# A change to a kernel

A Trainium2 kernel in Tile for eight cores. Each change is traced through the code before it is run; then its result is given, and at the end why.

## The reference

~~~python
import numpy as np
import jax
import jax.numpy as jnp
def _softmax(x, axis=-1):
    return jax.nn.softmax(x, axis=axis)
def _gelu(x):
    return jax.nn.gelu(x, approximate=True)
def _silu(x):
    return jax.nn.silu(x)
def _sigmoid(x):
    return jax.nn.sigmoid(x)
def _layernorm(x, axis=-1, eps=1e-05):
    m = jnp.mean(x, axis=axis, keepdims=True)
    v = jnp.var(x, axis=axis, keepdims=True)
    return (x - m) / jnp.sqrt(v + eps)
def _scatter_add(tgt, idx, src, axis=0):
    return tgt.at[idx].add(src)
def _segment_sum(src, seg, n):
    return jax.ops.segment_sum(src, seg, n)
kernel_name = 'mk_rec_standalone_d1_rec_r8_4ff927'
def setup_float32(seed: int=0):
    np.random.seed(seed)
    _w = jnp.asarray
    def _rec_inputs():
        import jax
        import jax.numpy as jnp
        _rk = jax.random.key(0)
        r_feature_emb = -0.000611745 + 1.00059 * jax.random.normal(jax.random.fold_in(_rk, 1), (512, 39, 64), jnp.float32)
        return r_feature_emb
    r_feature_emb = _rec_inputs()
    def _L0_rec_setup():
        import jax, jax.numpy as jnp
        import numpy as np
        B, F, D = (1024, 39, 64)
        UNITS = [64, 64, 64]
        key = jax.random.key(0)
        ks = jax.random.split(key, 16)
        inp = {'feature_emb': jax.random.normal(ks[0], (B, F, D), dtype=jnp.float32)}
        for i in range(3):
            inp[f'gw{i + 1}'] = jax.random.normal(ks[1 + i], (D, D), dtype=jnp.float32) * (1.0 / np.sqrt(D))
            inp[f'gb{i + 1}'] = jnp.zeros((D,), dtype=jnp.float32)
        m_prev = F
        for i, u in enumerate(UNITS):
            fan_in = F * m_prev
            inp[f'cw{i + 1}'] = jax.random.normal(ks[5 + i], (u, F, m_prev), dtype=jnp.float32) * (1.0 / np.sqrt(fan_in))
            inp[f'cb{i + 1}'] = jnp.zeros((u,), dtype=jnp.float32)
            m_prev = u
        inp['fcW'] = jax.random.normal(ks[9], (1, sum(UNITS)), dtype=jnp.float32) * (1.0 / np.sqrt(sum(UNITS)))
        inp['fcb'] = jnp.zeros((1,), dtype=jnp.float32)
        return inp
    _L0_rec_all = _L0_rec_setup()
    _L0_rec_in = {k: v for k, v in _L0_rec_all.items() if k in ('gw1', 'gb1', 'gw2', 'gb2', 'gw3', 'gb3', 'cw1', 'cb1', 'cw2', 'cb2', 'cw3', 'cb3', 'fcW', 'fcb')}
    del _L0_rec_all
    return {'r_feature_emb': r_feature_emb, 'L0_rec_gw1': _L0_rec_in['gw1'], 'L0_rec_gb1': _L0_rec_in['gb1'], 'L0_rec_gw2': _L0_rec_in['gw2'], 'L0_rec_gb2': _L0_rec_in['gb2'], 'L0_rec_gw3': _L0_rec_in['gw3'], 'L0_rec_gb3': _L0_rec_in['gb3'], 'L0_rec_cw1': _L0_rec_in['cw1'], 'L0_rec_cb1': _L0_rec_in['cb1'], 'L0_rec_cw2': _L0_rec_in['cw2'], 'L0_rec_cb2': _L0_rec_in['cb2'], 'L0_rec_cw3': _L0_rec_in['cw3'], 'L0_rec_cb3': _L0_rec_in['cb3'], 'L0_rec_fcW': _L0_rec_in['fcW'], 'L0_rec_fcb': _L0_rec_in['fcb']}
def reference_float32(r_feature_emb, L0_rec_gw1, L0_rec_gb1, L0_rec_gw2, L0_rec_gb2, L0_rec_gw3, L0_rec_gb3, L0_rec_cw1, L0_rec_cb1, L0_rec_cw2, L0_rec_cb2, L0_rec_cw3, L0_rec_cb3, L0_rec_fcW, L0_rec_fcb):
    import jax
    import jax.numpy as jnp
    def _L0_rec_ref(feature_emb, gw1, gb1, gw2, gb2, gw3, gb3, cw1, cb1, cw2, cb2, cw3, cb3, fcW, fcb):
        import jax, jax.numpy as jnp
        import numpy as np
        B, F, D = (1024, 39, 64)
        UNITS = [64, 64, 64]
        X0 = feature_emb
        X = X0
        layers = [(gw1, gb1, cw1, cb1), (gw2, gb2, cw2, cb2), (gw3, gb3, cw3, cb3)]
        pools = []
        for gw, gb, cw, cb in layers:
            H = jnp.einsum('bhd,de->bhe', X0, gw) + gb
            Xn = jnp.einsum('bhd,bmd,ohm->bod', H, X, cw) + cb[None, :, None]
            pools.append(Xn.sum(axis=-1))
            X = Xn
        rep = jnp.concatenate(pools, axis=-1)
        return rep @ fcW.T + fcb
    y = _L0_rec_ref(r_feature_emb, L0_rec_gw1, L0_rec_gb1, L0_rec_gw2, L0_rec_gb2, L0_rec_gw3, L0_rec_gb3, L0_rec_cw1, L0_rec_cb1, L0_rec_cw2, L0_rec_cb2, L0_rec_cw3, L0_rec_cb3, L0_rec_fcW, L0_rec_fcb)
    return y
_drawn_inputs = setup_float32
def setup_float32(seed=0):
    import zlib
    import numpy as np
    out = dict(_drawn_inputs(seed))
    spreads = {'L0_rec_gb1': (0.0, 0.1),
     'L0_rec_gb2': (0.0, 0.1),
     'L0_rec_gb3': (0.0, 0.1),
     'L0_rec_cb1': (0.0, 0.1),
     'L0_rec_cb2': (0.0, 0.1),
     'L0_rec_cb3': (0.0, 0.1)}
    factors = {}
    for name, (base, spread) in spreads.items():
        noise = np.random.default_rng([zlib.crc32(name.encode()), seed]).standard_normal(out[name].shape)
        drawn = base * np.exp(spread * noise) if base else spread * noise
        out[name] = jnp.asarray(drawn.astype(out[name].dtype))
    for name, factor in factors.items():
        out[name] = (out[name] * factor).astype(out[name].dtype)
    return out
def setup_inputs():
    return {k: jnp.asarray(v).astype(jnp.bfloat16) for k, v in setup_float32(0).items()}
def reference(**inputs):
    out = reference_float32(**{k: v.astype(jnp.float32) for k, v in inputs.items()})
    return jax.tree.map(lambda v: v.astype(jnp.bfloat16), out)
~~~

## The kernel

This version passes the check below. Parts that the changes do not touch are left out, as marked.

~~~python
from contextlib import ExitStack
import concourse.bass as bass
import concourse.tile as tile
from concourse import mybir
from concourse.masks import make_identity
BF = mybir.dt.bfloat16
F32 = mybir.dt.float32
AF = mybir.ActivationFunctionType
ALU = mybir.AluOpType
NT = 32
CT = 8
# ... lines 12 to 21 stand in the diff
class Plan:
    LAT = 0.12
    START = {"POOL": 0.58, "DVE": 0.19, "SP": 0.12}
    def __init__(self, slots):
        self.tasks = []
        self.by = {}
        self.slots = {k: list(range(n)) for k, n in slots.items()}
        self.users = {}
        self.kind = {}
        self.where = {}
    def add(self, name, eng, dur, deps=(), fn=None, key=0.0, alloc=(), uses=(), nbytes=None, alts=None):
        t = dict(alts=alts or {}, eng0=eng, name=name, eng=eng, dur=dur, deps=list(deps), fn=fn, key=key, alloc=list(alloc), nbytes=nbytes,
                 uses=list(uses), seq=len(self.tasks))
        assert name not in self.by, name
        self.tasks.append(t)
        self.by[name] = t
        for kind, buf in t["alloc"]:
            self.kind[buf] = kind
            self.users.setdefault(buf, set()).add(name)
        for buf in t["uses"]:
            self.users.setdefault(buf, set()).add(name)
    def run(self):
        fin, queues, free = {}, {}, dict(self.START)
# ... lines 45 to 56 left out
        while pending:
# ... lines 58 to 62 left out
            for e in list(queues):
# ... lines 64 to 67 left out
                for entry in q:
                    _, _, dur, t = entry
# ... lines 70 to 78 left out
                    for kind, _ in t["alloc"]:
                        need[kind] = need.get(kind, 0) + 1
                    if any(len(self.slots[k]) < n for k, n in need.items()):
                        continue
                    for kind, buf in t["alloc"]:
                        self.where[buf] = self.slots[kind].pop(0)
                    end = now + dur
                    t["eng"], t["dur"] = e, dur
# ... lines 87 to 93 stand in the diff
                        f = end + self.LAT
                    fin[t["name"]] = f
                    for buf in {b for _, b in t["alloc"]} | set(t["uses"]):
                        left[buf].discard(t["name"])
                        if not left[buf]:
                            last = max(fin[n] for n in self.users[buf])
                            release.append((last, self.kind[buf], self.where[buf]))
                            nxt.append(last)
# ... lines 102 to 117 left out
        for _, t in self.order:
            if t["fn"] is not None:
                t["fn"](t["eng"]) if t["alts"] else t["fn"]()
def kernel(tc, ins, outs):
    nc = tc.nc
    x = ins["r_feature_emb"]
    gw = [ins[f"L0_rec_gw{i}"] for i in (1, 2, 3)]
    gb = [ins[f"L0_rec_gb{i}"] for i in (1, 2, 3)]
    cw = [ins[f"L0_rec_cw{i}"] for i in (1, 2, 3)]
    cb = [ins[f"L0_rec_cb{i}"] for i in (1, 2, 3)]
    fcW, fcb = ins["L0_rec_fcW"], ins["L0_rec_fcb"]
    out = outs[0]
    with ExitStack() as es:
        es.enter_context(nc.allow_non_contiguous_dma(reason="small strided loads"))
        const = es.enter_context(tc.sbuf_pool(name="const", bufs=1))
# ... lines 133 to 181 stand in the diff
            return pools[P.kind[buf]][P.where[buf]]
        def PSV(buf, parts, shape, dt):
            t = small[:, 200:512] if P.kind[buf] == "Q" else banks[P.kind[buf]][P.where[buf]]
            n = 1
            for d in shape:
                n *= d
            v = t[0:parts, :] if dt == F32 else t[0:parts, :].bitcast(dt)
            v = v[:, 0:n]
            if len(shape) == 2:
                v = v.rearrange("p (a b) -> p a b", b=shape[1])
            return v
        def copy(eng, dst, src):
            (nc.scalar.copy if eng == "ACT" else nc.vector.tensor_copy)(dst, src)
# ... lines 195 to 309 stand in the diff
                nc.tensor.matmul(ps[:, q:q + 1], lhsT=cw3s[:, 2 * q:2 * q + 2, :].rearrange("p a b -> p (a b)"), rhs=fcs[:, 2:3], start=True, stop=True)
            nc.tensor.matmul(ps[0:64, 19:20], lhsT=cw3s[:, 38, :], rhs=fcs[:, 2:3], start=True, stop=True)
        def f_w3t():
            ps = PSV("w3p", 128, [20], F32)
            v = w3t[:].rearrange("p (q a) -> p q a", a=2)
# ... lines 315 to 343 stand in the diff
        def f_wcs():
            nc.scalar.copy(wc[:], small[0:40, 128:129])
# ... lines 346 to 353 stand in the diff
                nc.tensor.transpose(ps[:, t, :], B(src)[:, t, :], ident[:])
        gwd = lambda i: [f"wg{i}"]
        for c in range(NCH):
            g, q = c // 2 * 2, c % 2
            for i in (2, 1) if (1, c) in DMAH else (2,):
                k = (-5.95, -5.94, 1.1, 1.2)[c] + (0.05 if i == 1 else 0)
                hr, xh, b, hb = f"hr{i}{c}", f"xh{i}{c}", f"hw{i}{c}", f"hq{i}{c}"
                P.add(f"hqp{i}{c}", "PE", 0.2, [f"xc{c}"] + gwd(i), lambda i=i, c=c, hb=hb: f_hps(hb, i, c), k, [("Q", hb)])
                def f_hq(e, i=i, hb=hb, xh=xh):
                    dst, src = B(xh)[:, :, 0:39], PSV(hb, 128, [CT, 39], F32)
                    if e == "ACT":
                        nc.scalar.activation(dst, src, AF.Identity, bias=gbs[i][:])
                    else:
                        nc.vector.tensor_scalar(dst, src, gbs[i][:], None, ALU.add)
                P.add(f"hqe{i}{c}", "ACT", 0.45, [f"hqp{i}{c}", "mset3"], f_hq, -4, [("xh", xh)], uses=[hb], alts={"DVE": (0.45, 50)})
                P.add(f"hwp{i}{c}", "PE", 0.57, [f"hqe{i}{c}", "ident"], lambda b=b, xh=xh: f_hrow(b, xh), -4, [("S", b)], uses=[xh])
                def f_e(e, i=i, c=c, b=b, hr=hr):
                    copy(e, XM(1, c)[0:40, :] if i == 2 else B(hr)[:], PSV(b, 40, [CN], BF))
                P.add(f"h{i}e{c}", "ACT", 0.92, [f"hwp{i}{c}"], f_e, -4, [("hr", hr)] if i == 1 else [], uses=[b], alts={"DVE": (0.6, 50)})
                if i == 2:
# ... lines 374 to 423 stand in the diff
            h = HOP(c, 2) if (l, c) in DMAH else B(f"hsb{s}")[:]
            (nc.gpsimd if e == "POOL" else nc.vector).tensor_tensor(out=B(f"pp{s}{kg}")[:], in0=h, in1=XR(l, c)[:, kg, :], op=ALU.mult)
        todo = {}
        started = set()
        def f_C(s, items):
            l = STEPS[s][0]
            acc = PSV(f"acc{s}", 128, [CT, 64], F32)
# ... lines 431 to 439 stand in the diff
            copy(e, B(f"X1_{c}")[:], PSV(f"acc{s}", 128, [CT, 64], F32))
        def f_g(c):
            for t in range(CT):
                nc.tensor.matmul(small[:, c * CT + t:c * CT + t + 1], lhsT=XM(1, c)[0:40, t * 128:(t + 1) * 128],
                                 rhs=wc[:], start=True, stop=True)
        def f_pf(s, c):
            z = PSV(f"acc{s}", 128, [CT, 64], F32) if c == NCH - 1 else B(f"zs{c}")[:]
            nc.vector.tensor_tensor(out=B(f"pf{c}")[:], in0=z, in1=B(f"X1_{c}")[:], op=ALU.mult)
        def f_zs(s, c):
            nc.scalar.copy(B(f"zs{c}")[:], PSV(f"acc{s}", 128, [CT, 64], F32))
        def f_cs(c):
# ... lines 451 to 486 stand in the diff
                    n4 = 4 - k0
                    items = []
                    if k0:
                        if not dm:
                            P.add(f"hsb{s}", "ACT", 0.92, [f"T{s}2"], lambda s=s: f_hsb(s), s - 1.8, [("hsb", f"hsb{s}")], uses=[f"T{s}2"])
# ... lines 492 to 510 stand in the diff
            else:
                P.add(f"g{c}", "PE", 0.26, [f"h2e{c}", "wcs"], lambda c=c: f_g(c), s + 0.1)
                if c < NCH - 1:
                    P.add(f"zs{c}", "ACT", 0.5, cds, lambda s=s, c=c: f_zs(s, c), s, [("zs", f"zs{c}")], uses=[f"acc{s}"])
                    P.add(f"pf{c}", "DVE", 0.34, [f"zs{c}", f"X1_{c}"], lambda s=s, c=c: f_pf(s, c), s + 0.9, [("pf", f"pf{c}")], uses=[f"zs{c}", f"X1_{c}"])
                else:
                    P.add(f"pf{c}", "DVE", 0.63, cds + [f"X1_{c}"], lambda s=s, c=c: f_pf(s, c), s, [("pf", f"pf{c}")], uses=[f"acc{s}", f"X1_{c}"])
                P.add(f"cs{c}", "PE", 0.2, [f"pf{c}", "mset4"], lambda c=c: f_cs(c), s + 0.5, uses=[f"pf{c}"])
# ... lines 519 to 537 left out
        with tc.collective(replica_groups=[list(range(8))], shared_outs=[every[:]], sems=1) as cc:
            (recv,) = cc.sems
            cc.remote_dma_broadcast_einops(every[:], mine[:], remote_sem=recv, repeat="R p f -> S p R f")
            cc.wait_inc(recv, 16, acquire=[every[:]])
        nc.sync.dma_start(out=out[:, :].rearrange("n a -> (n a)").unsqueeze(0), in_=every[:].rearrange("p r f -> p (r f)"))
~~~

## The check

Each version is built for the chip and then run in the instruction-level simulator with its race detector on. The run must end, and the outputs must be finite and agree with the reference within bounds. A version can fail by a data race, a semaphore race, a deadlock, NaN or inf, wrong values, a read of memory that it has not written, or a refusal by the build. The simulator fills memory that was never written with NaN and refuses most reads of bytes that still belong to an earlier tile. Tile gives a tile its slot at its first write; tiles of one tag take their slots in the order in which the code first writes them, while other ready work may be reordered; a deadlock over slots is found when the kernel is built.

## Change 1, to the kernel above

~~~diff
--- before.py
+++ after.py
@@ -12,10 +12,10 @@
 NCH = NT // CT
 CN = CT * 128
 ROW = 39 * 64
-WARM = 40
+WARM = 20
 STEPS = [(0, 0, 4), (0, 1, 4), (0, 2, 4), (0, 3, 4), (1, 0, 4), (1, 1, 4), (1, 2, 4), (1, 3, 4)]
 NS = len(STEPS)
-DMAH = {(1, 0), (1, 1), (1, 2), (1, 3)}
+DMAH = {(1, 1), (1, 2), (1, 3)}
 SOF = {(l, c): s for s, (l, c, _) in enumerate(STEPS)}
 def input_shard_spec():
     return {"r_feature_emb": (("core_a", "core_b", "hbm"), None, None)}
@@ -87,7 +87,7 @@
                     free[e] = end
                     if t["nbytes"] is not None:
                         x0 = max(end + (0.65 if e == "SP" else 1.1), dma_free)
-                        dma_free = x0 + t["nbytes"] / 360e3
+                        dma_free = x0 + t["nbytes"] / 331e3
                         f = dma_free + 0.95
                         ring[e].append(f)
                     else:
@@ -133,49 +133,50 @@
         dram = es.enter_context(tc.tile_pool(name="dram", bufs=1, space=bass.MemoryType.DRAM))
         psp = es.enter_context(tc.psum_pool(name="psp", bufs=1))
         es.enter_context(tc.manual_schedule())
-        NB = dict(T=3, S=1, H=1, Q=1, acc=2, hp=4, hp2=2, hr=2, xh=2, pr=4, prs=5, pp=6, hsb=2, x1s=4, zs=2, pf=2)
+        NB = dict(T=3, S=1, H=1, Q=1, acc=2, hp=2, hr=2, xh=2, pr=4, pl=4, pp=6, hsb=2, x1s=4, zs=2, pf=2)
         P = Plan(NB)
         wg = [const.tile([128, 128], BF, name=f"wg{i}") for i in range(3)]
         gbs = [const.tile([128, 1], BF, name=f"gbs{i}") for i in range(3)]
         cw1s = const.tile([64, 39, 39], BF, name="cw1s")
-        cw1p = const.tile([64, 13, 120], BF, name="cw1p")
+        cw1p = const.tile([64, 14, 128], BF, name="cw1p")
         cw2s = const.tile([64, 39, 64], BF, name="cw2s")
         cw3s = const.tile([64, 39, 64], BF, name="cw3s")
-        cw2p = const.tile([64, 13, 120], BF, name="cw2p")
+        cw2p = const.tile([64, 14, 128], BF, name="cw2p")
         fcs = const.tile([64, 3], BF, name="fcs")
-        cbs = const.tile([64, 2], BF, name="cbs")
+        cbs = const.tile([64, 3], BF, name="cbs")
         fcbs = const.tile([1, 1], BF, name="fcbs")
         ident = const.tile([128, 128], BF, name="ident")
         blk = const.tile([128, 2], BF, name="blk")
         blkf = const.tile([128, 2], F32, name="blkf")
         xc = [const.tile([128, CT, 39], BF, name=f"xc{c}") for c in range(NCH)]
         groups = [(0, 0, 1), (0, 1, 1), (0, 2, 2), (1, 0, 2), (1, 2, 2)]
-        xrt = [[const.tile([120 if l else 121, 4, 2 * CN], BF, name=f"xr{l}_{u}") for u in range(2)] for l in range(2)]
-        xrg = {(l, c): xrt[l][c // 2][0:120, :, (c % 2) * CN:(c % 2 + n) * CN] for l, c, n in groups}
-        hop = {g: t for g, t in ((0, xrt[0][0]), (2, xrt[0][1])) if (1, g) in DMAH}
-        if len(hop) == 1:
-            hop = {2: xrt[0][0]}
-        hdg = {c: dram.tile([40, 2 * CN], BF, name=f"hd{c}") for c in hop}
+        xrt = [[const.tile([128, 4, 2 * CN], BF, name=f"xr{l}_{u}") for u in range(2)] for l in range(2)]
+        xrg = {(l, c): xrt[l][c // 2][:, :, (c % 2) * CN:(c % 2 + n) * CN] for l, c, n in groups}
+        HU = {1: (1, xrt[0][0][:, :, 0:CN], [0]), 2: (2, xrt[0][1], [2, 3])}
+        hdg = {g: dram.tile([40, n * CN], BF, name=f"hd{g}") for g, (n, _, _) in HU.items()}
+        unit = {g + q: (g, q) for g, (n, _, _) in HU.items() for q in range(n)}
         xd0 = dram.tile([40, NCH * CN], BF, name="xd0")
         xdg = {(l, c): xd0[:, c * CN:(c + n) * CN] if l == 0 else dram.tile([40, n * CN], BF, name=f"xd{l}_{c}")[:] for l, c, n in groups}
         gof = {(l, c + q): (l, c, q) for l, c, n in groups for q in range(n)}
-        xmt = [const.tile([121, NCH * CN], BF, name=f"xm{l}") for l in range(2)]
+        xmt = [const.tile([40, NCH * CN], BF, name=f"xm{l}") for l in range(2)]
+        xlo = [const.tile([64, NCH, CN // 2], BF, name=f"xlo{l}") for l in range(2)]
+        LOC = {c: n for n, c in enumerate(sorted(c for _, c in DMAH))}
+        hlo = const.tile([64, len(LOC), CN // 2], BF, name="hlo")
         def XM(l, c, n=1):
             return xmt[l][:, c * CN:(c + n) * CN]
         def XR(l, c):
             _, g, q = gof[l, c]
             return xrg[l, g][:, :, q * CN:(q + 1) * CN]
         def HOP(c, hg):
-            return hop[c // 2 * 2][0:121 if hg == 3 else 120, hg, (c % 2) * CN:(c % 2 + 1) * CN]
-        w = [const.tile([121, 13, 64], BF, name=f"w{l}") for l in range(2)]
-        ones = const.tile([32, 64], BF, name="ones")
-        oned = dram.tile([1, 2 * CN], BF, name="oned")
+            g, q = unit[c]
+            return hlo[:, LOC[c], :] if hg == 3 else HU[g][1][:, hg, q * CN:(q + 1) * CN]
+        w = [const.tile([128, 14, 64], BF, name=f"w{l}") for l in range(2)]
         w3t = const.tile([64, 40], BF, name="w3t")
         wc = const.tile([40, 1], BF, name="wc")
         kc = const.tile([1, 1], F32, name="kc")
         small = psp.tile([128, 512], F32, name="small")
-        shapes = dict(hp=([128, CT, 128], BF), hp2=([128, CT, 248], BF), pr=([120, 4, CN], BF), prs=([121, CN], BF), pp=([120, CN], BF),
-                      hsb=([120, CN], BF), x1s=([128, CT, 64], BF), zs=([128, CT, 64], BF), hr=([40, CN], BF), xh=([128, CT, 128], BF), pf=([128, CT, 64], BF))
+        shapes = dict(hp=([128, 4, CT, 128], BF), pr=([128, 4, CN], BF), pl=([64, CN // 2], BF), pp=([128, CN], BF),
+                      hsb=([128, CN], BF), x1s=([128, CT, 64], BF), zs=([128, CT, 64], BF), hr=([40, CN], BF), xh=([128, CT, 128], BF), pf=([128, CT, 64], BF))
         pools = {k: [const.tile(sh, dt, name=f"{k}{n}") for n in range(NB[k])] for k, (sh, dt) in shapes.items()}
         banks = {k: [psp.tile([128, 512], F32, name=f"ps{k}{n}") for n in range(NB[k])] for k in ("T", "S", "H", "acc")}
         def B(buf):
@@ -195,115 +196,132 @@
         issue = {"SP": nc.sync, "POOL": nc.gpsimd}
         def dma(name, q, dst, src, nbytes, key, deps=(), dur=0.56):
             P.add(name, q, dur if q == "SP" else 0.53, deps, lambda e=q: issue[e].dma_start(out=dst, in_=src), key, nbytes=nbytes,
-                  alts={"SP": (dur, key)} if q == "POOL" else {"POOL": (0.55, key if name[:4] == "br00" else key + 20)} if key < -6 else {})
+                  alts={} if name in ("xm00_0", "xd0") else {"SP": (dur, key)} if q == "POOL" else {"POOL": (0.55, key if name[:4] == "br00" else key + 20)} if key < -6 else {})
         nc.scalar.preload_act_table(AF.Identity)
         P.add("ident", "POOL", 0.5, (), lambda: make_identity(nc, ident[:]), -9.75)
         def x_rows(c, n, rows):
             return bass.AP(x, c * 2 * CT * ROW, [[64, rows], [ROW, n * 2 * CT], [1, 64]])
         def split(ap):
             return ap.rearrange("h (b d) -> h b d", d=64)
-        dma("xm00_0", "SP", split(XM(0, 0)[0:40]), x_rows(0, 1, 40), 82e3, -10.1)
-        dma("xd0", "SP", split(xdg[0, 0]), x_rows(0, 1, 40), 82e3, -10)
-        dma("xd1", "POOL", split(xdg[0, 1]), x_rows(1, 1, 40), 82e3, -9.7)
-        dma("xd2", "SP", split(xdg[0, 2])[0:39], x_rows(2, 2, 39), 164e3, -6.75)
+        dma("xm00_0", "SP", split(XM(0, 0)[0:40]), x_rows(0, 1, 40), 157e3, -10.1)
+        dma("xd0", "SP", split(xdg[0, 0]), x_rows(0, 1, 40), 157e3, -10)
+        dma("xd1", "POOL", split(xdg[0, 1]), x_rows(1, 1, 40), 157e3, -9.7)
+        dma("xd2", "SP", split(xdg[0, 2])[0:39], x_rows(2, 2, 39), 320e3, -6.75)
         dma("xd2r", "SP", split(xdg[0, 2])[39:40], bass.AP(x, 0, [[64, 1], [64, 4 * CT], [1, 64]]), 4e3, -6.74)
         for i, k in ((0, -9.8), (2, -7.5), (1, -7)):
             q = "POOL"
-            dma(f"gw{i}", q, wg[i][0:64, 0:64], gw[i][:, :], 8e3, k, ["mset"])
+            dma(f"gw{i}", q, wg[i][0:64, 0:64], gw[i][:, :], 16e3, k, ["mset"])
             dma(f"gb{i}", q, gbs[i][0:64, :], gb[i][:].unsqueeze(1), 1e3, k)
             def f_dup(i=i):
                 nc.vector.tensor_copy(wg[i][64:128, 64:128], wg[i][0:64, 0:64])
                 nc.vector.tensor_copy(gbs[i][64:128, :], gbs[i][0:64, :])
             P.add(f"wg{i}", "DVE", 0.16, [f"gw{i}", f"gb{i}"], f_dup, -15)
         dma("cw1", "SP", cw1s[:], cw[0][:, :, :], 195e3, -9.6)
-        dma("cw3", "SP", cw3s[:], cw[2][:, :, :], 320e3, -4.95)
-        dma("cw2", "SP", cw2s[:], cw[1][:, :, :], 320e3, -4.94)
-        dma("fc", "SP", fcs[:], fcW[:, :].rearrange("a (g o) -> o (a g)", g=3), 10e3, -4.96)
+        dma("cw3", "SP", cw3s[:], cw[2][:, :, :], 320e3, -5.65)
+        dma("cw2", "SP", cw2s[:], cw[1][:, :, :], 320e3, -5.64)
+        dma("fc", "SP", fcs[:], fcW[:, :].rearrange("a (g o) -> o (a g)", g=3), 10e3, -5.66)
         for i in (1, 2):
             dma(f"cb{i}", "SP", cbs[:, i - 1:i], cb[i][:].unsqueeze(1), 4e3, -1)
-        dma("w0b", "SP", w[0][120:121, 12, :], cb[0][:].unsqueeze(0), 1e3, -6.5, dur=0.38)
-        dma("w1b", "SP", w[1][120:121, 12, :], fcW[:, 0:64], 1e3, -1)
+        dma("cb0", "SP", cbs[:, 2:3], cb[0][:].unsqueeze(1), 4e3, -6.6)
         dma("fcb", "SP", fcbs[:], fcb[:].unsqueeze(0), 1e3, -1)
         def f_mset():
             for i in range(3):
                 nc.vector.memset(wg[i][0:64, 64:128], 0.0)
                 nc.vector.memset(wg[i][64:128, 0:64], 0.0)
-        def f_mset2():
-            for t in pools["hp2"]:
-                nc.vector.memset(t[:, :, 240:248], 0.0)
+        onec = const.tile([128, 1], BF, name="onec")
+        def fill(e, dst, one=False):
+            if e == "DVE":
+                nc.vector.memset(dst, 1.0 if one else 0.0)
+            else:
+                n = dst.shape[2]
+                src = onec[:].unsqueeze(1).to_broadcast([128, CT, n]) if one else warm[:, 0:n].unsqueeze(1).to_broadcast([128, CT, n])
+                nc.scalar.copy(dst, src)
+        def f_mset2(e):
             for t in pools["hp"]:
-                nc.vector.memset(t[:, :, 120:128], 0.0)
-                nc.vector.memset(t[:, :, 120:121], 1.0)
-        def f_mset3():
+                fill(e, t[:, 3].rearrange("p a b -> p (a b)")[:, 0:CT * 32].rearrange("p (u r) -> p u r", r=32)[:, :, 24:32], True)
+        def f_ones(e, t):
+            t = t.rearrange("p a n -> p (a n)")
+            if e == "DVE":
+                nc.vector.memset(t.bitcast(F32), 1.00196075439453125)
+            else:
+                nc.scalar.copy(t, onec[0:64, :].to_broadcast([64, t.shape[1]]))
+        def f_mset3(e):
             for t in pools["xh"]:
-                nc.vector.memset(t[:, :, 40:128], 0.0)
-                nc.vector.memset(t[:, :, 39:40], 1.0)
+                fill(e, t[:, :, 40:128])
+                fill(e, t[:, :, 39:40], True)
         def f_mset0():
-            nc.vector.memset(ones[:], 1.0)
+            nc.vector.memset(onec[:], 1.0)
         warm = const.tile([128, 512], BF, name="warm")
         P.add("mset0", "DVE", 0.27, (), lambda: nc.vector.memset(warm[:], 0.0), -30)
         P.add("mset1", "DVE", 0.1, ["mset0"], f_mset0, -25)
-        P.add("one", "SP", 0.38, ["mset1"], lambda: nc.sync.dma_start(out=oned[0, :].rearrange("(a b) -> a b", b=64), in_=ones[:]), -6.74, nbytes=4e3)
-        for l in range(2):
-            dma(f"one{l}", "SP", xmt[l][120:121, :].rearrange("p (a n) -> p a n", a=2), oned[:].unsqueeze(1).to_broadcast([1, 2, 2 * CN]),
-                4e3, -6.4 if l == 0 else -1, ["one"], dur=0.38)
         def f_warm():
             nc.tensor.matmul(PSV("warm", 128, [256], F32), lhsT=warm[:, 0:128], rhs=warm[:, 256:512], start=True, stop=True)
         for n in range(WARM):
             P.add(f"warm{n}", "PE", 0.215, ["mset0"] + (["warm0"] if n else []), f_warm, -40 + 0.01 * n if n == 0 else 1000 + n, [("acc", "warm")] if n == 0 else [], uses=["warm"] if n else [])
         def f_mset4():
-            nc.vector.memset(cw1p[:], 0.0)
             nc.vector.memset(blk[:], 0.0)
             nc.vector.memset(blk[0:64, 0:1], 1.0)
             nc.vector.memset(blk[64:128, 1:2], 1.0)
             nc.vector.tensor_copy(blkf[:], blk[:])
+        def f_mset5():
+            nc.vector.memset(cw1p[:, 0:12, 0:110].rearrange("o (g k) (i j) -> o g k i j", k=4, j=10)[:, :, 3, :, 9:10], 0.0)
+            nc.vector.memset(cw1p[:, 12:14, :], 0.0)
+            nc.vector.memset(cw2p[:, 12:14, :], 0.0)
+        for nm, t in (("mx0", xlo[0]), ("mx1", xlo[1]), ("mh", hlo)):
+            n = t[:].shape[1] * CN // 2
+            P.add(nm, "ACT", 0.22 + n / 1400, ["mset1"], lambda e, t=t: f_ones(e, t[:]), {"mx0": -15, "mx1": -14, "mh": -13}[nm], alts={"DVE": (0.06 + n / 1920, 50)})
         P.add("mset", "DVE", 0.35, ["mset0"], f_mset, -28)
-        P.add("mset2", "DVE", 0.75, ["mset0"], f_mset2, -18)
-        P.add("mset4", "DVE", 1.1, ["mset0"], f_mset4, -17)
-        P.add("mset3", "DVE", 0.8, ["mset0"], f_mset3, -16)
+        P.add("mset2", "ACT", 0.55, ["mset0", "mset1"], f_mset2, -18, alts={"DVE": (0.25, 50)})
+        P.add("mset5", "DVE", 0.4, ["mset0"], f_mset5, -17)
+        P.add("mset3", "ACT", 1.4, ["mset0", "mset1"], f_mset3, -16, alts={"DVE": (0.8, 50)})
+        P.add("mset4", "DVE", 0.4, ["mset0"], f_mset4, -3)
         def f_xT(c):
             ps = PSV(f"xT{c}", 128, [CT, 40], BF)
             for t in range(CT):
                 nc.tensor.transpose(ps[:, t, :], XM(0, c)[0:40, t * 128:(t + 1) * 128], ident[0:40, 0:40])
         for c in range(NCH):
-            P.add(f"xT{c}", "PE", 0.45, ["ident", ("xm00_0", "xm01_0", "xm02_0", "xm02_0")[c]], lambda c=c: f_xT(c), -10 if c == 0 else -2.6 + .1 * c, [("S", f"xT{c}")])
+            P.add(f"xT{c}", "PE", 0.35, ["ident", ("xm00_0", "xm01_0", "xm02_0", "xm02_0")[c]], lambda c=c: f_xT(c), -10 if c == 0 else -2.6 + .1 * c, [("S", f"xT{c}")])
             P.add(f"xc{c}", "ACT" if c else "DVE", 0.43 if c else 0.3, [f"xT{c}"], lambda e="DVE", c=c: copy(e, xc[c][:], PSV(f"xT{c}", 128, [CT, 40], BF)[:, :, 0:39]),
                   -10 + 2.3 * c, uses=[f"xT{c}"], alts={"DVE": (0.3, 50)} if c else {})
-        def bcast(l, c, n, key, queues="s" * 12):
+        def bcast(l, c, n, key, queues="s" * 13):
             deps = [f"xd{c}"] + ["xd2r"] * (c == 2) if l == 0 else [f"xsb{c + q}" for q in range(n)]
-            v = xdg[l, c].rearrange("(g j) n -> j g n", j=10)
             for i, q in enumerate(queues):
-                dma(f"br{l}{c}_{i}", "SP" if q == "s" else "POOL", xrg[l, c][i * 10:i * 10 + 10, :, :], v, 81920 * n, key + 0.001 * i, deps, dur=0.38)
+                nr, p0 = (10, 10 * i) if i < 11 else (9, 110 + 9 * (i - 11))
+                v = xdg[l, c][0:4 * nr].rearrange("(g j) n -> j g n", j=nr)
+                dma(f"br{l}{c}_{i}", "SP" if q == "s" else "POOL", xrg[l, c][p0:p0 + nr, :, :], v, 8192 * nr * n, key + 0.001 * i, deps, dur=0.38)
             if l == 0 and c:
                 dma(f"xm0{c}_0", "SP", XM(0, c, n)[0:40, :], xdg[0, c], 82e3 * n, -8.4 if c == 1 else -6, deps, dur=0.38)
-            if (l, c) == (0, 1):
-                return
-            if (l, c) == (0, 2):
-                deps, c, n, src, key = deps + ["xd1"], 1, 3, xd0[:, CN:], -5.9
-            else:
-                src = xdg[l, c]
-                key = -8.5 if l == 0 else key + 0.15
-            for q in range(1, 3):
-                dma(f"xm{l}{c}_{q}", "SP", XM(l, c, n)[q * 40:q * 40 + 40, :], src, 82e3 * n, key, deps, dur=0.38)
+            k = {0: -8.6, 1: -6.6, 2: -5.65}[c] if l == 0 else key + 0.05
+            xls = dram.tile([24, n * CN], BF, name=f"xls{l}{c}")
+            dma(f"sx{l}{c}", "SP", xls[:].rearrange("(s k) n -> s k n", k=4), xdg[l, c][36:40].unsqueeze(0).to_broadcast([6, 4, n * CN]), 49e3 * n, k, deps, dur=0.56)
+            for q in range(n):
+                for b in range(2):
+                    o = q * CN + b * CN // 2
+                    dma(f"xl{l}{c + q}_{b}", "SP", xlo[l][32 * b:32 * b + 24, c + q, :], xls[:, o:o + CN // 2], 25e3, k + 0.1 + 0.01 * q, [f"sx{l}{c}", f"mx{l}"], dur=0.38)
         for l, c, n in groups:
             if (l, c) == (0, 0):
-                bcast(l, c, n, -9.4, "spsspsspsspp")
+                bcast(l, c, n, -9.4, "spsspsspssppp")
             else:
-                bcast(l, c, n, {(0, 1): -6.7, (0, 2): -5.7}.get((l, c), -5 if c == 0 else 1.5), "sspssspssssp" if (l, c) == (0, 1) else "s" * 12)
+                bcast(l, c, n, {(0, 1): -6.7, (0, 2): -5.7}.get((l, c), -5 if c == 0 else 1.5), "sspssspsssspp" if (l, c) == (0, 1) else "s" * 13)
         def f_cw1p():
-            main = cw1p[:, 0:12, :].rearrange("o (k g) (i j) -> o g k i j", k=4, j=10)
+            main = cw1p[:, 0:12, 0:110].rearrange("o (g k) (i j) -> o k i g j", k=4, j=10)
             for kg in range(4):
                 nj = min(10, 39 - kg * 10)
-                nc.vector.tensor_copy(main[:, :, kg, :, 0:nj],
-                                      cw1s[:, 0:36, kg * 10:kg * 10 + nj].rearrange("o (g i) j -> o g i j", i=12))
-            nc.vector.tensor_copy(cw1p[:, 12, :].rearrange("o (i j) -> o i j", j=40)[:, :, 0:39], cw1s[:, 36:39, :])
+                nc.vector.tensor_copy(main[:, kg, :, :, 0:nj], cw1s[:, 0:33, kg * 10:kg * 10 + nj].rearrange("o (i g) j -> o i g j", g=3))
+            for i in (11, 12):
+                p0 = 110 + 9 * (i - 11)
+                nc.vector.tensor_copy(cw1p[:, 0:12, p0:p0 + 9].rearrange("o (g k) j -> o g k j", k=4),
+                                      cw1s[:, 3 * i:3 * i + 3, 0:36].rearrange("o g (k j) -> o g k j", j=9))
+            for b in range(2):
+                nc.vector.tensor_copy(cw1p[:, 12 + b, 32 * b:32 * b + 24].rearrange("o (s k) -> o s k", k=4)[:, :, 0:3], cw1s[:, 33:39, 36:39])
+                nc.vector.tensor_copy(cw1p[:, 12 + b, 32 * b + 24:32 * b + 25], cbs[:, 2:3])
         def f_w1T():
-            pw = PSV("w1T", 120, [13, 64], BF)
-            for q in range(13):
+            pw = PSV("w1T", 128, [14, 64], BF)
+            for q in range(14):
                 nc.tensor.transpose(pw[:, q, :], cw1p[:, q, :], ident[0:64, 0:64])
-        P.add("cw1p", "DVE", 0.8, ["cw1", "mset4", "xc0"], f_cw1p, -4)
+        P.add("cw1p", "DVE", 1.3, ["cw1", "mset5", "xc0", "cb0"], f_cw1p, -4)
         P.add("w1T", "PE", 0.86, ["cw1p", "ident", "hps0"], f_w1T, -3, [("S", "w1T")])
-        P.add("w1", "DVE", 0.5, ["w1T"], lambda: nc.vector.tensor_copy(w[0][0:120], PSV("w1T", 120, [13, 64], BF)), -3, uses=["w1T"])
+        P.add("w1", "DVE", 0.5, ["w1T"], lambda: nc.vector.tensor_copy(w[0][:], PSV("w1T", 128, [14, 64], BF)), -3, uses=["w1T"])
         def f_w3():
             ps = PSV("w3p", 128, [20], F32)
             for q in range(19):
@@ -315,29 +333,35 @@
             nc.vector.tensor_copy(v[:, :, 0], ps[0:64, 0:20])
             nc.vector.tensor_copy(v[:, 0:19, 1], ps[64:128, 0:19])
             nc.vector.tensor_copy(w3t[:, 39:40], fcs[:, 1:2])
-        P.add("w3", "PE", 0.65, ["cw3", "fc"], f_w3, -1, [("S", "w3p")])
+        P.add("w3", "PE", 0.65, ["cw3", "fc"], f_w3, -2.9, [("S", "w3p")])
         P.add("w3t", "DVE", 0.2, ["w3", "fc"], f_w3t, -4, uses=["w3p"])
+        VH = ((0, 12), (12, 12), (24, 9), (33, 6))
         def f_v(hg):
-            n = 12 if hg < 3 else 3
+            h0, n = VH[hg]
             ps = PSV(f"v{hg}", 64, [n, 40], F32)
             for i in range(n):
-                nc.tensor.matmul(ps[:, i, :], lhsT=cw2s[:, hg * 12 + i, :], rhs=w3t[:], start=True, stop=True)
+                nc.tensor.matmul(ps[:, i, :], lhsT=cw2s[:, h0 + i, :], rhs=w3t[:], start=True, stop=True)
         def f_vs(e, hg):
-            ps = PSV(f"v{hg}", 64, [12 if hg < 3 else 3, 40], F32)
+            h0, n = VH[hg]
             if hg < 3:
-                dst = cw2p[:, 0:12, :].rearrange("m (k g) (i j) -> m g k i j", k=4, j=10)[:, hg]
-                copy(e, dst, ps.rearrange("m i (k j) -> m k i j", j=10))
-            else:
-                copy(e, cw2p[:, 12, :].rearrange("m (i k) -> m i k", k=40), ps)
+                copy(e, cw2p[:, 0:12, h0 // 3 * 10:(h0 + n) // 3 * 10].rearrange("m s (i j) -> m i s j", j=10),
+                     PSV(f"v{hg}", 64, [n * 40], F32).rearrange("m (i s j) -> m i s j", s=12, j=10))
+                return
+            ps = PSV(f"v{hg}", 64, [n, 40], F32)
+            for i in range(2):
+                copy(e, cw2p[:, 0:12, 110 + 9 * i:119 + 9 * i].rearrange("m (g k) j -> m g k j", k=4), ps[:, 3 * i:3 * i + 3, 0:36].rearrange("m g (k j) -> m g k j", j=9))
+            for b in range(2):
+                copy(e, cw2p[:, 12 + b, 32 * b:32 * b + 24].rearrange("m (s k) -> m s k", k=4), ps[:, :, 36:40])
+                copy(e, cw2p[:, 12 + b, 32 * b + 24:32 * b + 25], fcs[:, 0:1])
         def f_w2T():
-            pw = PSV("w2T", 120, [13, 64], BF)
-            for q in range(13):
+            pw = PSV("w2T", 128, [14, 64], BF)
+            for q in range(14):
                 nc.tensor.transpose(pw[:, q, :], cw2p[:, q, :], ident[0:64, 0:64])
         for hg in range(4):
-            P.add(f"v{hg}", "PE", 0.4, ["w3t", "cw2"], lambda hg=hg: f_v(hg), 0.1, [("S", f"v{hg}")])
-            P.add(f"vs{hg}", "ACT", 0.52 if hg < 3 else 0.26, [f"v{hg}"], lambda e, hg=hg: f_vs(e, hg), -4, uses=[f"v{hg}"], alts={"DVE": (0.6 if hg < 3 else 0.25, 50)})
-        P.add("w2T", "PE", 0.86, [f"vs{hg}" for hg in range(4)], f_w2T, 1.5, [("S", "w2T")])
-        P.add("w1l", "DVE", 0.5, ["w2T"], lambda: nc.vector.tensor_copy(w[1][0:120], PSV("w2T", 120, [13, 64], BF)), -4, uses=["w2T"])
+            P.add(f"v{hg}", "PE", 0.4, ["w3t", "cw2"], lambda hg=hg: f_v(hg), -2.8, [("S", f"v{hg}")])
+            P.add(f"vs{hg}", "ACT", 0.55 if hg < 3 else 1.4, [f"v{hg}"] + ["mset5"], lambda e, hg=hg: f_vs(e, hg), -4, uses=[f"v{hg}"], alts={"DVE": (0.6 if hg < 3 else 0.8, 50)})
+        P.add("w2T", "PE", 0.86, [f"vs{hg}" for hg in range(4)], f_w2T, -2.7, [("S", "w2T")])
+        P.add("w1l", "DVE", 0.5, ["w2T"], lambda: nc.vector.tensor_copy(w[1][:], PSV("w2T", 128, [14, 64], BF)), -4, uses=["w2T"])
         def f_wc():
             nc.tensor.matmul(small[0:40, 128:129], lhsT=w3t[:], rhs=cbs[:, 0:1], start=True, stop=True)
             nc.tensor.matmul(small[0:1, 130:131], lhsT=cbs[:, 1:2], rhs=fcs[:, 2:3], start=True, stop=True)
@@ -346,8 +370,8 @@
             nc.scalar.activation(kc[:], small[0:1, 130:131], AF.Identity, bias=fcbs[:], scale=64.0)
         P.add("wc", "PE", 0.15, ["w3t", "cb1", "cb2", "fc"], f_wc, 1)
         P.add("wcs", "ACT", 0.35, ["wc", "fcb"], f_wcs, 2)
-        def f_hps(buf, i, c):
-            nc.tensor.matmul(PSV(buf, 128, [CT, 39], F32), lhsT=wg[i][:], rhs=xc[c][:], start=True, stop=True)
+        def f_hps(buf, i, c, halves=False):
+            nc.tensor.matmul(PSV(buf, 128, [CT, 39], F32), lhsT=wg[i][:], rhs=xc[c][:].rearrange("p (b t) h -> p t b h", b=2) if halves else xc[c][:], start=True, stop=True)
         def f_hrow(buf, src):
             ps = PSV(buf, 128, [CT, 128], BF)
             for t in range(CT):
@@ -374,50 +398,68 @@
                     dma(f"xsb{c}", "SP", xdg[1, g][:, q * CN:(q + 1) * CN], XM(1, c)[0:40, :], 82e3, k, [f"h2e{c}"], dur=0.38)
                 else:
                     P.add(f"hsd{c}", "SP", 0.38, [f"h1e{c}"],
-                          lambda g=g, q=q, hr=hr: nc.sync.dma_start(out=hdg[g][:, q * CN:(q + 1) * CN], in_=B(hr)[:]), k, uses=[hr], nbytes=82e3)
-        for g in hop:
-            a = 0 if hop[g] is xrt[0][0] else 2
-            deps = [f"hsd{g}", f"hsd{g + 1}"]
-            prev = [f"P{SOF[0, c]}{hg}" for c in (a, a + 1) for hg in (0, 1, 3)] + [f"Q{SOF[0, c]}{kg}" for c in (a, a + 1) for kg in range(4)]
-            dma(f"oneh{g}", "SP", hop[g][120:121, 3, :], oned[:], 4e3, -4.7 if g == 0 else 1.7, ["one"] + prev, dur=0.38)
+                          lambda u=unit[c], hr=hr: nc.sync.dma_start(out=hdg[u[0]][:, u[1] * CN:(u[1] + 1) * CN], in_=B(hr)[:]), k, uses=[hr], nbytes=82e3)
+        for g, (n, hop, old) in HU.items():
+            deps = [f"hsd{g + q}" for q in range(n)]
+            prev = [f"P{SOF[0, c]}{hg}" for c in old for hg in (0, 1, 3)] + [f"Q{SOF[0, c]}{kg}" for c in old for kg in range(4)]
             deps += prev
-            v = hdg[g][0:36].rearrange("(g i) n -> i g n", i=12)
-            k = -4.9 if g == 0 else 1.6
-            for i in range(12):
-                dma(f"hb{g}_{i}", "SP", hop[g][i * 10:i * 10 + 10, 0:3, :], v[i].unsqueeze(0).to_broadcast([10, 3, 2 * CN]), 123e3, k + .001 * i, deps, dur=0.38)
-            for i in range(3):
-                dma(f"hb{g}_{12 + i}", "SP", hop[g][i * 40:i * 40 + 40, 3, :], hdg[g][36 + i:37 + i].to_broadcast([40, 2 * CN]), 164e3, k + .1, deps, dur=0.38)
-        PIECES = {"a": (0, 24, 10, "hp2"), "b": (24, 12, 10, "hp"), "c": (36, 3, 40, "hp"), "x": (0, 12, 10, "hp"), "y": (12, 12, 10, "hp")}
+            k = -4.9 if g < 2 else 1.6
+            for i in range(13):
+                nr, p0 = (10, 10 * i) if i < 11 else (9, 110 + 9 * (i - 11))
+                dma(f"hb{g}_{i}", "SP", hop[p0:p0 + nr, 0:3, :], hdg[g][3 * i:3 * i + 3].unsqueeze(0).to_broadcast([nr, 3, n * CN]), 6150 * nr * n, k + .001 * i, deps, dur=0.38)
+            hls = dram.tile([24, n * CN], BF, name=f"hls{g}")
+            dma(f"sh{g}", "SP", hls[:].rearrange("(s k) n -> s k n", k=4), hdg[g][33:39].unsqueeze(1).to_broadcast([6, 4, n * CN]), 49e3 * n, k, [f"hsd{g + q}" for q in range(n)], dur=0.56)
+            for q in range(n):
+                for b in range(2):
+                    o = q * CN + b * CN // 2
+                    dma(f"hl{g + q}_{b}", "SP", hlo[32 * b:32 * b + 24, LOC[g + q], :], hls[:, o:o + CN // 2], 25e3, k + .1, [f"sh{g}", "mh"], dur=0.38)
+        def HP(s):
+            return B(f"hp{s}")
         def f_rep(s, pc, eng):
             i = STEPS[s][0]
-            lo, n, copies, _ = PIECES[pc]
             ps = PSV("hpsx" if pc == "x" else f"hps{s}", 128, [CT, 39], F32)
-            dst = B(f"hp{s}{pc}")[:, :, 0:n * copies].rearrange("p t (i j) -> p t i j", j=copies)
-            src = ps[:, :, lo:lo + n].unsqueeze(3).to_broadcast([128, CT, n, copies])
-            if eng == "DVE":
-                nc.vector.tensor_scalar(dst, src, gbs[i][:], None, ALU.add)
+            hp = HP(s)
+            todo = []
+            if pc == "s":
+                for q in (11, 12):
+                    p0 = 110 + 9 * (q - 11)
+                    todo.append((hp[:, 0:3, :, p0:p0 + 9], ps[:, :, 3 * q:3 * q + 3].rearrange("p u g -> p g u").unsqueeze(3).to_broadcast([128, 3, CT, 9])))
+            elif pc == "l":
+                lo = hp[:, 3].rearrange("p a b -> p (a b)")[:, 0:CT * 32].rearrange("p (u r) -> p u r", r=32)[:, :, 0:24]
+                todo.append((lo.rearrange("p u (s k) -> p u s k", k=4), ps[:, :, 33:39].unsqueeze(3).to_broadcast([128, CT, 6, 4])))
             else:
-                nc.scalar.activation(dst, src, AF.Identity, bias=gbs[i][:])
-        def f_T(s, hg, pc):
+                g = 0 if pc == "x" else int(pc)
+                todo.append((hp[:, g, :, 0:110].rearrange("p u (i j) -> p u i j", j=10),
+                             ps[:, :, 0:33].rearrange("p u (i g) -> p u i g", g=3)[:, :, :, g].unsqueeze(3).to_broadcast([128, CT, 11, 10])))
+            for dst, src in todo:
+                if eng == "DVE":
+                    nc.vector.tensor_scalar(dst, src, gbs[i][:], None, ALU.add)
+                else:
+                    nc.scalar.activation(dst, src, AF.Identity, bias=gbs[i][:])
+        def f_T(s, hg):
+            hp = HP(s)
+            if hg == 3:
+                ps = PSV(f"T{s}{hg}", 64, [4, 128], BF)
+                lo = hp[:, 3].rearrange("p a b -> p (a b)")
+                for t in range(4):
+                    nc.tensor.transpose(ps[:, t, :], lo[:, t * 64:t * 64 + 64], ident[:])
+                return
             ps = PSV(f"T{s}{hg}", 128, [CT, 128], BF)
-            o = 120 if pc == "a" and hg == 1 else 0
-            src = B(f"hp{s}{pc}")[:, :, o:o + 128]
-            for t in range(CT):
-                nc.tensor.transpose(ps[:, t, :], src[:, t, :], ident[:])
+            for u in range(CT):
+                nc.tensor.transpose(ps[:, (u % 2) * 4 + u // 2, :], hp[:, hg, u, :], ident[:])
         def f_hsb(s):
-            nc.scalar.copy(B(f"hsb{s}")[:], PSV(f"T{s}2", 120, [CN], BF))
+            nc.scalar.copy(B(f"hsb{s}")[:], PSV(f"T{s}2", 128, [CN], BF))
         def H(s, hg):
             l, c, _ = STEPS[s]
-            return HOP(c, hg) if (l, c) in DMAH else PSV(f"T{s}{hg}", 121 if hg == 3 else 120, [CN], BF)
+            return HOP(c, hg) if (l, c) in DMAH else PSV(f"T{s}{hg}", 64 if hg == 3 else 128, [CN // 2 if hg == 3 else CN], BF)
         def f_prod(s, hg, k0):
             l, c, _ = STEPS[s]
             if hg == 3:
-                nc.vector.tensor_tensor(out=B(f"pr{s}3")[:], in0=H(s, 3), in1=XM(l, c), op=ALU.mult)
+                nc.vector.tensor_tensor(out=B(f"pr{s}3")[:], in0=H(s, 3), in1=xlo[l][:, c, :], op=ALU.mult)
                 return
             n = 4 - k0
             o = B(f"pr{s}{hg}")
-            o = o[:].unsqueeze(1) if n == 1 and P.kind[f"pr{s}{hg}"] == "prs" else o[:, 0:n, :]
-            nc.vector.tensor_tensor(out=o[0:120], in0=H(s, hg).unsqueeze(1).to_broadcast([120, n, CN]),
+            nc.vector.tensor_tensor(out=o[:, 0:n, :], in0=H(s, hg).unsqueeze(1).to_broadcast([128, n, CN]),
                                     in1=XR(l, c)[:, k0:4, :], op=ALU.mult)
         def f_pool(e, s, kg):
             l, c, _ = STEPS[s]
@@ -431,9 +473,12 @@
             todo[s] -= 1
             for t in range(CT):
                 for n, (buf, k, slot) in enumerate(items):
-                    K = 121 if slot == 12 else 120
-                    src = B(buf)[0:K, t * 128:(t + 1) * 128] if k is None else B(buf)[0:K, k, t * 128:(t + 1) * 128]
-                    nc.tensor.matmul(acc[:, t, :], lhsT=src, rhs=w[l][0:K, slot, :], start=s not in started,
+                    if slot == 12:
+                        src, wt = B(buf)[:, (t % 4) * 128:(t % 4) * 128 + 128], w[l][0:64, 12 + t // 4, :]
+                    else:
+                        src = B(buf)[:, t * 128:(t + 1) * 128] if k is None else B(buf)[:, k, t * 128:(t + 1) * 128]
+                        wt = w[l][:, slot, :]
+                    nc.tensor.matmul(acc[:, t, :], lhsT=src, rhs=wt, start=s not in started,
                                      stop=todo[s] == 0 and n == len(items) - 1, skip_group_check=True)
                     started.add(s)
         def f_x1(e, s, c):
@@ -451,36 +496,34 @@
             csv = small[:, 64:96].rearrange("p (a t) -> p a t", a=2)
             for tp in range(CT // 2):
                 nc.tensor.matmul(csv[:, :, c * (CT // 2) + tp], lhsT=B(f"pf{c}")[:, 2 * tp:2 * tp + 2, :], rhs=blk[:], start=True, stop=True)
-        P.add("hpsx", "PE", 0.2, ["xc0"] + gwd(0), lambda: f_hps("hpsx", 0, 0), -7, [("Q", "hpsx")])
+        P.add("hpsx", "PE", 0.2, ["xc0"] + gwd(0), lambda: f_hps("hpsx", 0, 0, True), -7, [("Q", "hpsx")])
         for s, (l, c, npool) in enumerate(STEPS):
             i = l
             dm = (l, c) in DMAH
             if not dm:
-                P.add(f"hps{s}", "PE", 0.2, [f"xc{c}"] + gwd(i), lambda s=s, i=i, c=c: f_hps(f"hps{s}", i, c), s - 2.2, [("H", f"hps{s}")])
+                P.add(f"hps{s}", "PE", 0.2, [f"xc{c}"] + gwd(i), lambda s=s, i=i, c=c: f_hps(f"hps{s}", i, c, True), s - 2.2, [("H", f"hps{s}")])
             seq = (2, 0, 1, 3) if npool else (0, 1, 2, 3)
-            bc = [f"br{l}{gof[l, c][1]}_{j}" for j in range(12)]
-            if s == 0:
-                pieces = [("b", "ACT", 0.96), ("x", "DVE", 1.15), ("y", "ACT", 0.96), ("c", "ACT", 0.96)]
-                src_of = {2: "b", 0: "x", 1: "y", 3: "c"}
-            elif dm:
-                pieces, src_of = [], {}
-                bc += [f"hb{c // 2 * 2}_{j}" for j in range(15)]
+            bc = [f"br{l}{gof[l, c][1]}_{j}" for j in range(13)]
+            if dm:
+                bc += [f"hb{unit[c][0]}_{j}" for j in range(13)]
             else:
-                pieces = [("b", "ACT", 0.96), ("a", "ACT", 1.77), ("c", "ACT", 0.96)]
-                src_of = {2: "b", 0: "a", 1: "a", 3: "c"}
-            for n, (pc, eng, dur) in enumerate(pieces):
-                P.add(f"rep{s}{pc}", eng, dur, ["hpsx" if pc == "x" else f"hps{s}", "mset2"], lambda s=s, pc=pc, eng=eng: f_rep(s, pc, eng),
-                      s - 1.3 + 0.05 * n if s else -8 + 0.05 * n, [(PIECES[pc][3], f"hp{s}{pc}")], uses=["hpsx" if pc == "x" else f"hps{s}"])
+                P.add(f"hpa{s}", "ACT", 0.0, ["hpsx" if s == 0 else f"hps{s}", "mset2"], None, s - 1.31 if s else -8.1, [("hp", f"hp{s}")])
+                for n, (pc, dur) in enumerate([("2", 0.87), ("s", 0.72), ("x" if s == 0 else "0", 0.87), ("1", 0.87), ("l", 0.36)]):
+                    eng = "DVE" if pc == "x" else "ACT"
+                    ps = "hpsx" if pc == "x" else f"hps{s}"
+                    P.add(f"rep{s}{pc}", eng, 1.0 if pc == "x" else dur, [ps, f"hpa{s}"], lambda s=s, pc=pc, eng=eng: f_rep(s, pc, eng),
+                          s - 1.3 + 0.05 * n if s else -8 + 0.05 * n, uses=[f"hp{s}", ps])
             cds = []
             for n, hg in enumerate(seq):
                 k = 0.05 * n
                 td, tu = ([], []) if dm else ([f"T{s}{hg}"], [f"T{s}{hg}"])
                 if not dm:
-                    pc = src_of[hg]
-                    P.add(f"T{s}{hg}", "PE", 0.57, [f"rep{s}{pc}", "ident"], lambda s=s, hg=hg, pc=pc: f_T(s, hg, pc), s - 1.6 + k, [("T", f"T{s}{hg}")],
-                          uses=[f"hp{s}{pc}"])
+                    src = ["l"] if hg == 3 else ["s", "x" if s == 0 and hg == 0 else str(hg)]
+                    P.add(f"T{s}{hg}", "PE", 0.3 if hg == 3 else 0.57, [f"rep{s}{pc}" for pc in src] + ["ident"], lambda s=s, hg=hg: f_T(s, hg), s - 1.6 + k, [("T", f"T{s}{hg}")],
+                          uses=[f"hp{s}"])
                 if hg == 3:
-                    P.add(f"P{s}3", "DVE", 0.62, td + (bc if dm else []) + [f"xm{l}{gof[l, c][1] if l else min(c, 1)}_{q}" for q in (1, 2)] + [f"xm0{gof[0, c][1]}_0"] * (l == 0) + [f"one{l}"] + ([f"oneh{c // 2 * 2}"] if dm else []), lambda s=s: f_prod(s, 3, 0), s + k, [("prs", f"pr{s}3")], uses=tu)
+                    lo = [f"xl{l}{c}_{b}" for b in range(2)] + ([f"hl{c}_{b}" for b in range(2)] if dm else [])
+                    P.add(f"P{s}3", "DVE", 0.34, td + lo, lambda s=s: f_prod(s, 3, 0), s + k, [("pl", f"pr{s}3")], uses=tu)
                     items = [(f"pr{s}3", None, 12)]
                 else:
                     k0 = npool if hg == 2 else 0
@@ -492,19 +535,19 @@
                         for kg in range(k0):
                             P.add(f"Q{s}{kg}", "POOL", 2.08, ([] if dm else [f"hsb{s}"]) + bc, lambda e, s=s, kg=kg: f_pool(e, s, kg), s + 0.01 * kg,
                                   [("pp", f"pp{s}{kg}")], uses=[] if dm else [f"hsb{s}"], alts={"DVE": (0.62, s + 0.4 - 0.01 * kg)})
-                            P.add(f"CQ{s}{kg}", "PE", 0.29, [f"Q{s}{kg}", f"acc{s}"], lambda s=s, kg=kg: f_C(s, [(f"pp{s}{kg}", None, kg * 3 + 2)]),
+                            P.add(f"CQ{s}{kg}", "PE", 0.29, [f"Q{s}{kg}", f"acc{s}"], lambda s=s, kg=kg: f_C(s, [(f"pp{s}{kg}", None, 8 + kg)]),
                                   s + 0.3, uses=[f"pp{s}{kg}", f"acc{s}"])
                             cds.append(f"CQ{s}{kg}")
                     if n4:
                         P.add(f"P{s}{hg}", "DVE", 0.05 + 0.55 * n4, td + bc, lambda s=s, hg=hg, k0=k0: f_prod(s, hg, k0), s + k,
-                              [("prs" if n4 == 1 else "pr", f"pr{s}{hg}")], uses=tu)
-                        items = [(f"pr{s}{hg}", None if n4 == 1 else q, (k0 + q) * 3 + hg) for q in range(n4)]
+                              [("pr", f"pr{s}{hg}")], uses=tu)
+                        items = [(f"pr{s}{hg}", q, hg * 4 + k0 + q) for q in range(n4)]
                 if items:
                     P.add(f"C{s}{hg}", "PE", 0.036 * 8 * len(items), [f"P{s}{hg}", f"acc{s}"], lambda s=s, items=items: f_C(s, items), s + 0.2 + k,
                           uses=[items[0][0], f"acc{s}"])
                     cds.append(f"C{s}{hg}")
             todo[s] = len(cds)
-            wd = ["w1", "w0b"] if l == 0 else ["w1l", "w1b"]
+            wd = ["w1"] if l == 0 else ["w1l"]
             P.add(f"acc{s}", "PE", 0.0, wd + ([f"P{s}{seq[1]}"] if dm else [f"T{s}{seq[1]}"]), None, s - 0.5, [("acc", f"acc{s}")])
             if l == 0:
                 P.add(f"X1_{c}", "ACT", 0.5, cds, lambda e, s=s, c=c: f_x1(e, s, c), s - 1.4, [("x1s", f"X1_{c}")], uses=[f"acc{s}"], alts={"DVE": (0.6, 50)})
~~~

### Trace

1. Hunks in order.
 - Constants: `WARM` 40→20; (1,0) leaves `DMAH`; the plan's DMA rate changes.
 - Buffers: `hp` becomes `[128,4,CT,128]` x2; `prs` and `hp2` go, `pl` `[64,512]` x4 comes; `xrt` takes 128 partitions; `xlo`, `hlo` and `HU` are new; `w` becomes `[128,14,64]`.
 - Loads and fills: `cb0` replaces `w0b`; `w1b` and the `one*` DMAs go; `f_ones`, `onec` and `mset5` are new.
 - Broadcasts: 13 strips plus `xls`/`xl`.
 - Weights: `f_cw1p`, `VH`, `f_vs`, and 14 transposes.
 - Main loop: `hb`/`hl` DMAs, `f_rep`, `f_T`, `f_prod`, `f_C`, slots now `hg*4+kg`.

2. Do the strips cover 128 partitions? Strips 0..10 take 10 rows each, 0..109. Strip 11 starts at 110, strip 12 at 119, 9 rows each, ending at 127. With nr=10 the source is rows 0:40 as g=4; with nr=9 it is rows 0:36. So h=0..32 meets all 40 columns and h=33..38 meets columns 0..35. The other 6x4=24 pairs go to `xlo`. The partition is complete.

3. Do the weights match? `cw1p` main: `cw1s[:,0:33]` as `(i g)` goes to slot g*4+k, position i*10+j. Column j=9 of k=3 is zeroed by `mset5`. Strips 11 and 12 take `cw1s[:,33:36]` and `[:,36:39]`. Slots 12 and 13 are zeroed whole, then 24 products land at 32b and `cbs[:,2:3]` at 32b+24. For layer 1, chunk `VH[0]` is 12x40 = 480 floats, viewed `(i s j)` with i=4, s=12, j=10; an h triple is 120 = s*10+j with s=g*4+k. It fills columns 0:40, then 40:80, 80:110. `vs3` handles 33..38. `w1T` uses 14*64*2 = 1792 bytes and `v0` 1920 bytes, both within a 2048-byte bank. These agree.

4. Does the permuted batch order return? `rearrange("p (b t) h -> p t b h", b=2)` puts tile b*4+t at u=2t+b. `f_T` stores u at `(u % 2) * 4 + u // 2` = 4b+t: u=0→0, u=3→5, u=7→7. For hg=3 a transpose takes 64 columns, u=2t at rows 0..31 and u=2t+1 at rows 32..63. `xlo` rows 32b..32b+23 hold column half b. `f_C` at tile t reads columns (t%4)*128 with weight slot 12+t//4, whose other half is zero. Tile 0 uses slot 12, tile 5 slot 13 column block 1, tile 7 block 3. Consistent.

5. Are all read bytes written? `xlo` and `hlo` are filled whole by `mx0`, `mx1`, `mh` before the 24-row DMAs, through deps `mx{l}` and `mh`. `hp[3]` columns 24..31 of each unit come from `mset2`, 0..23 from piece "l"; columns past 256 are never read. Pieces "s" and g fill 0..127 for g=0..2. `pl` is written over all 64 rows. Nothing unwritten is read there.

6. Is `hop` overwritten too early? `HU[1]` reuses chunk 0 of `xrt[0][0]`; `prev` lists P00, P01, P03 and Q00..Q03, the readers of chunk 0 (step 0 has npool 4, so no P02). `HU[2]` waits for chunks 2 and 3. Closed by `deps += prev`, apart from what Tile itself orders.

7. Space. The printed SBUF tiles per partition sum to about 207,640 bytes (xrt 65,536; pr 32,768; xmt and hp 16,384 each; pp 12,288; xlo 8,192; the remainder 56,088), against about 208 KiB, which the Trainium skill's SBUF page gives as usable. Some 5 KB remains for padding of small tiles and for `mine` and `every`, whose sizes are in omitted lines. Before the change the sum was about 6 KB less. This cannot be closed fully but shows no overflow.

8. What does `f_ones` write? On ACT, `nc.scalar.copy` of `onec`, 1.0 everywhere. On DVE, `nc.vector.memset(t.bitcast(F32), 1.00196075439453125)`, meant to place two bf16 ones per word. Two ones are 0x3F803F80; the fraction 0x3F80 is 16256/2^23 = 0.0019378662109375. The literal's fraction is 0.001953125 + 0.00000762939453125 = (16384+64)/2^23 = 16448/2^23, which is 0x4040. The word is therefore 0x3F804040. Its low half is bf16 0x4040: exponent 0x80, mantissa 0x40, value 3.0. Its high half is 1.0. On the DVE path every word holds a 3.0 and a 1.0, so alternate elements are wrong.

9. Do these elements reach a result? Rows 0..23 of each half are overwritten by DMA; row 24 stays, and meets weight `cbs[:,2:3]` (layer 0) or `fcs[:,0:1]` (layer 1). Rows 25..31 have zero weight. With `xlo[0]` from DVE, half of the d columns receive 3·cb instead of cb. With `xlo[1]`, the term that becomes the pool of X1 after multiplication by X1 is tripled on half the columns; with `hlo` also from DVE, it is nine times. Both are far above bf16 rounding; the second distorts a third of the representation.

10. Is the DVE branch taken? `alts={"DVE": (..., 50)}` offers each fill to DVE at a low priority. ACT's work ahead: `mset2` 0.55, `mset3` 1.4, `mx0` 0.22+2048/1400 = 1.68, `mx1` 1.68, `mh` 1.32; 6.6 in all. DVE's own early work is `mset0` 0.27, `mset` 0.35, `mset1` 0.1, `mset5` 0.4, done near 1.3 from a start of 0.19. Its next, `xc0`, needs `xm00_0`, which lands near 0.12+0.56+0.65+0.47+0.95 = 2.75, and then a transpose. DVE thus stands idle for about 1.5 to 2 while ready fills queue on ACT, and the fills take it 0.8 and 1.13. The picking rule sits in the omitted lines of `run`, so the choice is not fully printed; with `alts` as a second queue, an idle DVE taking at least one of `mx0`, `mx1`, `mh` is what the numbers give.

11. Is the fill legal? The targets are in SBUF, `[64, 2048]` bf16 seen as 1024 fp32 words for each `xlo` and `[64, 1536]` seen as 768 for `hlo`, an even count at an aligned start. The build has no printed reason to refuse it, and the 3.0 is finite, so no NaN arises.

12. Forecast: indices, coverage and ordering close. The remaining fault is the fp32 fill constant, which puts 3.0 beside 1.0 in the bias row whenever DVE does the fill, likely under the plan's timings. The run should end with finite, wrong outputs. The residual chances are that the plan keeps all three fills on ACT, or that space runs out.

Verdict before the run: it gives wrong values (chance of passing: 13 in 100).

### Result

The version gave wrong values.

~~~text
AssertionError: relative error 2.916698e+00 > 2e-2
assert 2.916698049633823 < 0.02
~~~

## Trying a fix

Step 8 found this fault. The printed 2.916698e+00 against 2e-2 fits its 3.0 beside 1.0, met by both `xlo[1]` and `hlo` on chunks 1 to 3. The repair has to supply 1 + 16256/2^23 = 1.0019378662109375; no other printed fill packs two values.

~~~diff
--- before.py
+++ after.py
@@ -243,5 +243,5 @@
             t = t.rearrange("p a n -> p (a n)")
             if e == "DVE":
-                nc.vector.memset(t.bitcast(F32), 1.00196075439453125)
+                nc.vector.memset(t.bitcast(F32), 1.0019378662109375)
             else:
                 nc.scalar.copy(t, onec[0:64, :].to_broadcast([64, t.shape[1]]))
~~~

The new literal is exact in fp32 and has the bits 0x3F803F80, so both bf16 halves are 1.0 in each of the three tiles, the same as the ScalarE path writes. Shapes, order, slots and space stay as they were, and the failing version already built and ran to its comparison. What remains is a second value error hidden under the large one, which the traced indices and weights make unlikely. Chance of passing: 93 in 100.

The patched version passed the check.

The pass confirms that the fp32 literal was the fault. The patch cures it, adds no order and gives up nothing of the change; no other printed fill needs mending. "met by both `xlo[1]` and `hlo` on chunks 1 to 3" is a guess: it needs `mx1` and `mh` on DVE, which left-out lines of `run` decide. "The repair has to supply" holds only while the fp32 view is kept: a `memset` of 1.0 on the bf16 view would write the same bytes. The patched version was not run on a chip.

## Why change 1 failed

A fill through a wider view writes bits, so its literal has to decode to the wanted value in each half; this comes from the code and the bf16 format. Before the change the row of ones came from `memset(ones[:], 1.0)` on a bf16 tile, carried by DMA, with no packed literal. A chip would be harmed as well: the constant is wrong in the program itself.

The trace in hindsight. The forecast was right, by the real cause; steps 8 and 9 decided it, and their arithmetic recounts.

Step 10 has one false point. "Its next, `xc0`" is wrong: `mset4` needs only `mset0`, is on DVE with key -3 and lasts 0.4, so the early work it can do ends near 1.7, not 1.3. Its "0.8 and 1.13" match the DVE times of `mset3` and of `mx0` or `mx1`; `mh` would take 0.06 + 1536/1920 = 0.86. The step's conclusion rested on left-out lines; since the patched version differs only in a literal on the DVE branch, its pass settles that DVE performs at least one fill.

Step 3's "24 products" is wrong for layer 0: `f_cw1p` copies `[:, :, 0:3]`, so 18 land in each of slots 12 and 13, and the fourth column keeps its zeros. Step 6 wrongly counts `P03` among the readers of chunk 0 of `xrt[0][0]`: with hg=3 `f_prod` reads `xlo`, so that wait is only extra. Neither slip touches the verdict.

Step 7's open space doubt is settled for this check: both versions build. The trace named no second fault, and none showed.

To carry over. When a change fills bf16 memory through an fp32 view, decode the literal into its two 16-bit halves; and where a task has an alternative engine, check that each branch writes the wanted values wherever a result uses them.
